# A change to a kernel

A Trainium2 kernel in raw Bass. Each change is traced through the code before it is run; then its result is given, and at the end why.

## The inputs

The reference program's inputs, by name, type and shape:

~~~text
x: float32 [4, 512, 512]
ctx_512: float32 [4, 512, 128]
L0_xattn_W_k: float32 [128, 128]
L0_xattn_b_k: float32 [128]
L0_xattn_ln_gamma: float32 [512]
L0_xattn_ln_beta: float32 [512]
L0_ffn_Wg: float32 [8, 512]
L0_ffn_W1: float32 [8, 352, 512]
L0_ffn_W2: float32 [8, 352, 512]
L0_ffn_W3: float32 [8, 512, 352]
~~~

## The kernel

This version passes the check below. Parts that the changes do not touch are left out, as marked.

~~~python
from contextlib import ExitStack
import numpy as np
import concourse.bass as bass
from concourse import mybir
ALU = mybir.AluOpType
ACT = mybir.ActivationFunctionType
F32, F16, BF16, I32, U32 = mybir.dt.float32, mybir.dt.float16, mybir.dt.bfloat16, mybir.dt.int32, mybir.dt.uint32
AX = mybir.AxisListType
P = 128
B, N, D = 4, 512, 512
C = 128
E, H = 8, 352
T = B * N
TPB = N // P
G = T // P
DC = D // P
HCH = [(0, 128), (128, 128), (256, 96)]
HC = len(HCH)
TOPK = 2
NT = (TOPK * T + E * (P - 1)) // P
# ... lines 21 to 25 left out
WH = W12N // 2
EARLY = 2
# ... lines 28 to 35 stand in the diff
WSCALE = 2.0 ** 15
def wait(eng, sem, value):
    if isinstance(value, int) and value <= 0:
        return
    eng.wait_ge(sem, value)
def build(nc, x, xT, ctxT, wkT, bk, gamma, beta, wgT, w12, w3, out):
    ctx = ExitStack()
    with ctx:
        def sb(name, shape, dt=F32):
            return ctx.enter_context(nc.sbuf_tensor(name, shape, dt))
        def sem(name):
            return ctx.enter_context(nc.semaphore(name))
        bank = [ctx.enter_context(nc.psum_tensor(f"bank{i}", [P, 512], F32)) for i in range(8)]
        n_table = nc.dram_tensor("n_table", [T, ROW], F32, kind="Internal").ap()
        Wp = sb("Wp", [P, (E + 1) * 2 * W12N], F16)
# ... lines 51 to 54 left out
        xT_s = stage[:, 0:DC * N]
# ... lines 56 to 78 left out
        below = sb("below", [P, P], F16)
        ones16 = sb("ones16", [P, P], F16)
        iota = sb("iota", [P, P])
        thr = sb("thr", [P, NTHR])
# ... lines 83 to 88 stand in the diff
        spare_a = sb("spare_a", [P, 2])
        spare_p = sb("spare_p", [1, 16])
        ones = sb("ones", [P, P])
# ... lines 92 to 118 left out
        ssq = sb("ssq", [P, 2])
        vd = sb("vd", [P, 2])
# ... lines 121 to 127 stand in the diff
        wden = sb("wden", [P, G])
        wrow = sb("wrow", [P, G, 4])
        oh = sb("oh", [P, G, TOPK, E], F16)
# ... lines 131 to 135 left out
        pick = sb("pick", [P, TPB * TOPK, E])
        eoff = sb("eoff", [P, TPB, E], F16)
        emask = sb("emask", [P, E])
        ecode = sb("ecode", [P, E])
# ... lines 140 to 146 stand in the diff
        posi = sb("posi", [P, G * TOPK], I32)
        qi = sb("qi", [P, G * TOPK], I32)
        ri = sb("ri", [P, G * TOPK], I32)
        qf = sb("qf", [P, G * TOPK], F16)
        rf = sb("rf", [P, G * TOPK], F16)
        steps8 = sb("steps8", [P, P, TPB * TOPK], F16)
        tok16 = sb("tok16", [P, G, TOPK], F16)
# ... lines 154 to 158 left out
        COLS = TPB * TOPK
        oh_r = xT_s[:, 0:P * COLS].bitcast(F16).rearrange("p (a r c) -> p a r c", r=P, c=COLS)
        oh_c = xT_s[:, P * COLS:2 * P * COLS].bitcast(F16).rearrange("p (a r c) -> p a r c", r=P, c=COLS)
# ... lines 162 to 173 left out
        s_const = sem("s_const")
# ... lines 175 to 178 left out
        s_xT = sem("s_xT")
# ... lines 180 to 192 left out
        s_kvp, s_kv, s_kneg, s_kvc, s_kvjp, s_kvj = [sem(n) for n in ("s_kvp", "s_kv", "s_kneg", "s_kvc", "s_kvjp", "s_kvj")]
        s_Gp, s_G, s_op, s_o, s_ogp, s_prod, s_mp, s_msq, s_kvg = [
            sem(n) for n in ("s_Gp", "s_G", "s_op", "s_o", "s_ogp", "s_prod", "s_mp", "s_msq", "s_kvg")]
        s_dl, s_ed, s_wd, s_w1, s_w2, s_wi = [sem(n) for n in ("s_dl", "s_ed", "s_wd", "s_w1", "s_w2", "s_wi")]
        s_bn, s_mv, s_va, s_al, s_S, s_T, s_L, s_E, s_ei, s_x1 = [
            sem(n) for n in ("s_bn", "s_mv", "s_va", "s_al", "s_S", "s_T", "s_L", "s_E", "s_ei", "s_x1")]
        s_xn, s_sq, s_vd, s_vr, s_rs, s_n, s_nTp, s_nT, s_scp, s_sc, s_top, s_ti = [
            sem(n) for n in ("s_xn", "s_sq", "s_vd", "s_vr", "s_rs", "s_n", "s_nTp", "s_nT", "s_scp", "s_sc", "s_top", "s_ti")]
        s_r = sem("s_r")
        s_oh, s_cs, s_rank, s_cntp, s_pick, s_pos, s_rq, s_rqf, s_ohp, s_ohr, s_ohc, s_tab, s_sel, s_tabT, s_gp, s_et, s_eoff, s_esp, s_jcol = [
            sem(n) for n in ("s_oh", "s_cs", "s_rank", "s_cntp", "s_pick", "s_pos", "s_rq", "s_rqf", "s_ohp", "s_ohr", "s_ohc", "s_tab",
                             "s_sel", "s_tabT", "s_gp", "s_et", "s_eoff", "s_esp", "s_jcol")]
        s_idx = sem("s_idx")
        s_ng = [sem(f"s_ng{i}") for i in range(3)]
# ... lines 207 to 213 stand in the diff
            if all(isinstance(v, int) for _, v in waits):
                return
            if eng is nc.vector or eng.engine == nc.vector.engine:
                eng.memset(spare_v[:, site:site + 1], 0.0)
            else:
                eng.tensor_tensor(spare_p[0:1, site:site + 1], half[0:1, :], half[0:1, :], ALU.add)
# ... lines 220 to 223 left out
        def lead(b, i, k=1):
            return (b, i + k) if i + k < TPB else (b + 1, i + k - TPB)
        def real(b):
            return 0 <= b < B
        def body_slots(b):
            return [(b - 1, TPB - 1)] + [(b, i) for i in range(TPB - 1)]
        def batches(slot):
            for b in range(B + 2):
                for b_, i in body_slots(b)[:1 if b > B else TPB]:
# ... lines 233 to 235 left out
        def score_bank(g):
            return bank[2 + g % 3] if g > G - TPB else bank[7]
# ... lines 238 to 244 stand in the diff
        @block.sync
        def _(eng):
# ... lines 247 to 251 left out
            eng.dma_start(xT_s, xT[0]).then_inc(s_xT, 16)
            for dst, src in ((gam_s[:, :], gamma.to_broadcast([P, N])), (beta_s[:, :], beta.to_broadcast([P, N]))):
# ... lines 254 to 262 left out
            def slot(b, i):
                g = g_of(b, i) + XAHEAD
                if g < G:
                    if g >= G - TPB:
                        eng.wait_ge(s_kvp, g - (G - TPB) + 1)
# ... lines 268 to 276 stand in the diff
                    eng.wait_ge(s_x1, g + 1)
                    eng.dma_start(orows[bass.ds(g, 1)].rearrange("a p d -> (a p) d"), x_s[g]).then_inc(s_xl[g], 16)
                    eng.wait_ge(s_n, g + 1)
# ... lines 280 to 286 stand in the diff
            eng.wait_ge(s_zr, 1)
            eng.dma_start(out[T:T + P, :], zrow[:, :]).then_inc(s_zst, 16)
            router_store(B - 1)
            eng.wait_ge(s_sct, 16 * NT)
        @block.gpsimd
        def _(eng):
            eng.memset(ident[:, :], 0.0).then_inc(s_const, 1)
            eng.memset(below[:, :], 1.0).then_inc(s_const, 1)
            eng.memset(ones[:, :], 1.0).then_inc(s_const, 1)
            eng.memset(half[:, :], -0.5).then_inc(s_const, 1)
            eng.memset(inv_d[:, :], 1.0 / D).then_inc(s_const, 1)
            eng.memset(eps_x[:, :], XEPS).then_inc(s_const, 1)
            eng.memset(guard[:, :], 1e-30).then_inc(s_const, 1)
            eng.wait_ge(s_const, 7)
            eng.affine_select(out=ident[:, :], in_=ident[:, :], compare_op=ALU.not_equal, fill=1.0, base=0,
                              pattern=[[-1, P]], channel_multiplier=1).then_inc(s_const, 1)
            eng.affine_select(out=below[:, :], in_=below[:, :], compare_op=ALU.is_gt, fill=0.0, base=0,
                              pattern=[[1, P]], channel_multiplier=-1).then_inc(s_const, 1)
            eng.memset(ones16[:, :], 1.0).then_inc(s_const, 1)
            eng.memset(zero8[:, :], 0.0).then_inc(s_const, 1)
            for dst, step, n, first, mul in ((iota, 1, P, 0, 0), (thr, P, NTHR, 0, 0), (tok1, P, G, 1, 1), (dump1, 0, 1, T + 1, 1),
                                             (ecode, NTHR, E, 0, 0), (epart, 0, E, 0, 1)):
# ... lines 309 to 318 stand in the diff
                g, k = g_of(b, i), i % 2
                eng.wait_ge(s_va, g + 1)
                wait(eng, s_T, g - 1)
                eng.tensor_tensor(alpha[:, k:k + 1], va[:, k:k + 1], half[:, :], ALU.pow).then_inc(s_al, 1)
            def norm(b, i):
                g, k = g_of(b, i), i % 2
                eng.wait_ge(s_sq, g + 1)
                eng.tensor_tensor(vd[:, k:k + 1], ssq[:, k:k + 1], inv_d[:, :], ALU.mult).then_inc(s_vd, 1)
                eng.wait_ge(s_vd, g + 1)
                eng.tensor_tensor(vr[:, k:k + 1], vd[:, k:k + 1], eps_x[:, :], ALU.add).then_inc(s_vr, 1)
                eng.wait_ge(s_vr, g + 1)
                wait(eng, s_n, g - 1)
                eng.tensor_tensor(rstd[:, k:k + 1], vr[:, k:k + 1], half[:, :], ALU.pow).then_inc(s_rs, 1)
                hold(eng, 0, (s_rs, g + 1), (s_stn[g % 4], 16 * (g // 4)), (s_nTp, g - 3))
                eng.tensor_scalar(n_t[g % 4], x_s[g], xneg[:, k:k + 1], rstd[:, k:k + 1], ALU.add, ALU.mult).then_inc(s_n, 1)
            def gamma_keys(b):
                eng.wait_ge(s_kvc, b + 1)
# ... lines 336 to 341 stand in the diff
                    scale(bn_, in_)
                n = TPB * (b + 1) + i - (TPB - 1)
                if n == 2 * E - 1:
                    eng.wait_ge(s_wmax, 1)
                    eng.tensor_tensor(wrs[:, :], wsum[:, :], half[:, 0:1].to_broadcast([P, E]), ALU.pow).then_inc(s_wrs, 1)
                b1, i1 = lag(b, i, 1)
                if real(b1):
# ... lines 349 to 359 stand in the diff
            eng.wait_ge(s_wst, 16 * B)
            eng.wait_ge(s_zst, 16)
            def gather(t):
# ... lines 363 to 366 left out
                eng.indirect_dma_start(out=ng[t % 3], out_offset=None, in_=n_table,
                                       in_offset=bass.IndirectOffsetOnAxis(ap=gidx[:, t:t + 1], axis=0)).then_inc(s_ng[t % 3], 16)
# ... lines 369 to 372 left out
            eng.tensor_tensor(w3rs[:, :], w3sum[:, :], half[:, 0:1].to_broadcast([P, E]), ALU.pow).then_inc(s_w3r, 1)
# ... lines 374 to 383 left out
        def _(eng):
# ... lines 385 to 391 left out
            def kvj_evac(b):
                eng.wait_ge(s_kvjp, b + 1)
                wait(eng, s_op, b)
                eng.activation(kvj_s[:, :, :].rearrange("p a n -> p (a n)"), bank[1][:, :], ACT.Copy).then_inc(s_kvj, 1)
# ... lines 396 to 406 left out
            def slot(b, i):
# ... lines 408 to 410 left out
                b3, i3 = lag(b, i, 3)
                if real(b3):
                    g = g_of(b3, i3)
# ... lines 414 to 421 stand in the diff
                    wait(eng, s_ei, g - 1)
                    eng.activation(L_s[:, k, :], L_s[:, k, :], ACT.Exp, scale=-1.0, bias=lmin[:, k:k + 1],
                                   accum_out=esum[:, k:k + 1]).then_inc(s_E, 1)
# ... lines 425 to 431 stand in the diff
                    g, k = g_of(b1, i1), i1 % 2
                    eng.wait_ge(s_xn, g + 1)
                    wait(eng, s_vd, g - 1)
                    wait(eng, s_sq, g)
                    eng.activation(junk[:, :], x_s[g], ACT.Square, bias=xneg[:, k:k + 1],
# ... lines 437 to 444 stand in the diff
                if n == 19:
                    w3_square(3)
            def w3_square(k):
# ... lines 448 to 452 left out
                if k > 2:
                    eng.wait_ge(s_x1, G)
                eng.activation(w3junk[k > 2], W3[:, e * W3N:(e + 1) * W3N], ACT.Square, accum_out=w3sq[:, e:e + 1]).then_inc(s_w3q, 1)
            def router_exp(b):
                eng.wait_ge(s_dl, b + 1)
                cols = bass.ds(b * TPB, TPB)
                eng.activation(edl[:, cols], dlt[:, cols], ACT.Exp).then_inc(s_ed, 1)
            def squares(k, h):
                eng.wait_ge(s_w[k], 16)
                wait(eng, s_wq, 2 * k + h)
                eng.activation(wjunk, wst[k][:, h * WH:(h + 1) * WH], ACT.Square,
                               accum_out=wsq[:, k, h:h + 1]).then_inc(s_wq, 1)
# ... lines 465 to 507 left out
            def tile(t):
# ... lines 509 to 527 left out
                if t > 0:
                    eng.wait_ge(s_yp, t)
                    eng.wait_ge(s_wm, t)
# ... lines 531 to 537 stand in the diff
            mT_evac(0)
            w12_high(1, 0)
# ... lines 540 to 545 left out
        def _(eng):
            def centre_keys(b):
                eng.wait_ge(s_kv, b + 1)
                eng.tensor_scalar(kneg[:, :], ksum[:, :], -1.0 / N, None, ALU.mult).then_inc(s_kneg, 1)
                eng.wait_ge(s_kneg, b + 1)
                eng.tensor_scalar(kv_s[:, :], kv_s[:, :], kneg[:, 0:1], None, ALU.add).then_inc(s_kvc, 1)
# ... lines 552 to 555 left out
            def square_in(b):
                eng.wait_ge(s_ogp, b + 1)
                eng.wait_ge(s_o, b + 1)
                wait(eng, s_mp, b)
                eng.tensor_tensor(prod_s[:, :], bank[0][:, :], oT_s[:, :], ALU.mult).then_inc(s_prod, 1)
            def mean_square(b):
                eng.wait_ge(s_mp, b + 1)
                eng.tensor_scalar(msq[:, :], bank[1][:, 0:TPB], N * SEPS * XEPS, None, ALU.add).then_inc(s_msq, 1)
# ... lines 564 to 569 left out
            def scale_in(b, i):
                g, k = g_of(b, i), i % 2
                eng.wait_ge(s_mv, g + 1)
                eng.wait_ge(s_msq, b + 1)
# ... lines 574 to 580 stand in the diff
                eng.wait_ge(s_wi, q + 1)
# ... lines 582 to 598 stand in the diff
                eng.tensor_tensor(pick[:, 0:m * TOPK, :].rearrange("p (g k) e -> p g k e", k=TOPK), oh[:, g0:g0 + m, :, :],
                                  bank[0][:, 0:m * E].rearrange("p (g e) -> p g e", e=E)[:, :, None, :].to_broadcast([P, m, TOPK, E]),
                                  ALU.mult).then_inc(s_pick, 1)
                eng.wait_ge(s_pick, q + 1)
                with nc.allow_low_precision(reason="whole numbers up to 16384"):
                    eng.tensor_reduce(posi[:, cols], pick[:, 0:m * TOPK, :], AX.X, ALU.add).then_inc(s_pos, 1)
                eng.wait_ge(s_pos, q + 1)
                eng.tensor_scalar(ri[:, cols], posi[:, cols], P - 1, None, ALU.bitwise_and).then_inc(s_rq, 1)
                eng.tensor_scalar(qi[:, cols], posi[:, cols], 7, None, ALU.arith_shift_right).then_inc(s_rq, 1)
                eng.wait_ge(s_rq, 2 * q + 1)
                eng.tensor_copy(rf[:, cols], ri[:, cols]).then_inc(s_rqf, 1)
# ... lines 610 to 616 stand in the diff
                shape = [P, P, m * TOPK]
                eng.wait_ge(s_rqf, 2 * q + 1)
                eng.tensor_tensor(oh_r[:, a, :, ring], steps8[:, :, ring], rf[:, None, cols].to_broadcast(shape), ALU.is_equal).then_inc(s_ohp, 1)
                eng.wait_ge(s_rqf, 2 * q + 2)
                eng.tensor_tensor(oh_c[:, a, :, ring], steps8[:, :, ring], qf[:, None, cols].to_broadcast(shape), ALU.is_equal).then_inc(s_ohc, 1)
# ... lines 622 to 637 stand in the diff
                eng.wait_ge(s_wsum, 1)
                eng.tensor_tensor(wsum[:, :], wsum[:, :], guard[:, :], ALU.max).then_inc(s_wmax, 1)
            def weight_scale():
                eng.wait_ge(s_wrs, 1)
                eng.tensor_scalar(wscale[:, :], wrs[:, :], WSCALE, None, ALU.mult).then_inc(s_wsc, 1)
                eng.tensor_scalar(winvh[:, :], wrs[:, :], 2.0 ** 7 / (WSCALE * NSCALE), None, ALU.mult).then_inc(s_winv, 1)
                eng.reciprocal(wrec[:, :], wrs[:, :]).then_inc(s_wrec, 1)
                eng.wait_ge(s_wrec, 1)
                eng.tensor_scalar(winv[:, :], wrec[:, :], 1.0 / (WSCALE * NSCALE), None, ALU.mult).then_inc(s_winv, 1)
            def w12_low(k, h):
# ... lines 648 to 651 left out
                cols = slice(h * WH, (h + 1) * WH)
                high = Wp[:, 2 * k * W12N:(2 * k + 1) * W12N]
                low = Wp[:, (2 * k + 1) * W12N:(2 * k + 2) * W12N]
                eng.scalar_tensor_tensor(low[:, cols], wst[k][:, cols], wscale[:, k:k + 1], high[:, cols],
# ... lines 656 to 667 stand in the diff
                    eng.tensor_tensor_reduce(L_s[:, k, :], L_s[:, k, :], beta_s[:, :], 1.0, 3.0e38, ALU.add, ALU.min,
                                             lmin[:, k:k + 1]).then_inc(s_L, 1)
                b1, i1 = lag(b, i, 1)
                if real(b1):
                    g, k = g_of(b1, i1), i1 % 2
                    eng.wait_ge(s_E, g + 1)
                    eng.reciprocal(einv[:, k:k + 1], esum[:, k:k + 1]).then_inc(s_ei, 1)
# ... lines 675 to 677 left out
                    eng.scalar_tensor_tensor(x_s[g], L_s[:, k, :], einv[:, k:k + 1], x_s[g], ALU.mult, ALU.add,
# ... lines 679 to 699 stand in the diff
                    eng.wait_ge(s_scp, g + 3)
# ... lines 701 to 724 stand in the diff
            eng.memset(spare_v[:, 15:16], 0.0).then_inc(s_ti, 1)
            eng.wait_ge(s_const, NCONST)
            eng.tensor_copy(steps8[:, :, :], iota[:, :, None].to_broadcast([P, P, TPB * TOPK])).then_inc(s_eoff, 1)
            eng.tensor_copy(tok16[:, :, :], tok1[:, :, None].to_broadcast([P, G, TOPK])).then_inc(s_eoff, 1)
            eng.tensor_copy(eoff[:, :, :], ecode[:, None, :].to_broadcast([P, TPB, E])).then_inc(s_eoff, 1)
            eng.tensor_tensor(espread[:, :], epart[:, :], ecode[:, :], ALU.subtract).then_inc(s_esp, 1)
            eng.wait_ge(s_esp, 1)
            eng.tensor_tensor_reduce(espread[:, :], espread[:, :], emask[:, :], 1.0, 0.0, ALU.mult, ALU.add, jcol[:, :]).then_inc(s_jcol, 1)
            centre_keys(0)
            eng.wait_ge(s_gam, 16 * 2)
# ... lines 735 to 750 stand in the diff
            then(eng.tensor_reduce(ntile[:, :], cmp_n[:, :, :], AX.X, ALU.add))
            then(eng.tensor_scalar(ntile[:, :], ntile[:, :], 1.0, None, ALU.max))
            then(eng.tensor_tensor_scan(tend[:, :], ntile[:, :], zero8[:, :], 0.0, ALU.add, ALU.add))
            then(eng.tensor_tensor(start[:, :], tend[:, :], ntile[:, :], ALU.subtract))
# ... lines 755 to 761 stand in the diff
            then(eng.tensor_scalar(tfree[:, 0:NQ], bank[6][:, 0:NQ], 0.0, dump1[:, 0:1], ALU.is_equal, ALU.mult))
            eng.scalar_tensor_tensor(sidx[:, :], bank[6][:, 0:NQ], -1.0, tfree[:, 0:NQ], ALU.add, ALU.add).then_inc(s_idx, 1)
            then(eng.tensor_tensor(cmp_t, iota[:, 0:NQ, None].to_broadcast([P, NQ, E]),
                                   tend[:, None, :].to_broadcast([P, NQ, E]), ALU.is_ge))
            then(eng.tensor_reduce(ecol[:, :], cmp_t, AX.X, ALU.add))
# ... lines 767 to 771 left out
            def w3_scale():
                eng.wait_ge(s_w3r, 1)
                eng.tensor_scalar(w3sc[:, :], w3rs[:, :], WSCALE, None, ALU.mult).then_inc(s_w3sc, 1)
                eng.reciprocal(w3rec[:, :], w3rs[:, :]).then_inc(s_w3rec, 1)
# ... lines 776 to 780 left out
            def w3_low(t, e, c):
                r = t % 2
                eng.wait_ge(s_w3h, HC * t + c + 1)
                eng.scalar_tensor_tensor(w3p[r][:, W3N + c * D:W3N + (c + 1) * D], W3[:, bass.ds(e * W3N + c * D, D)],
                                         w3sc[:, bass.ds(e, 1)], w3p[r][:, c * D:(c + 1) * D], ALU.mult, ALU.subtract).then_inc(s_w3l, 1)
            def low_rows(t):
                if t < NT:
                    eng.wait_ge(s_mT, t + 1)
                    eng.scalar_tensor_tensor(nTm[t % 2][:, D:2 * D], bank[5][:, :], NSCALE, nTm[t % 2][:, 0:D], ALU.mult,
                                             ALU.subtract).then_inc(s_ml, 1)
            def tile(t):
                r = t % 2
                if t < NT:
# ... lines 794 to 796 left out
                    eng.tensor_scalar(wsel[:, :], ng[t % 3][:, D + 2:D + 4], ecol[:, t:t + 1], yinv[:, bass.ds(e, 1)],
                                      ALU.is_equal, ALU.mult).then_inc(s_ws, 1)
                    eng.wait_ge(s_ws, t + 1)
                    wait(eng, s_y, t - 1)
                    eng.tensor_tensor_reduce(wmul[:, :], wsel[:, :], ng[t % 3][:, D:D + 2], 1.0, 0.0, ALU.mult, ALU.add,
                                             wm[:, r:r + 1]).then_inc(s_wm, 1)
                if t > 0:
# ... lines 804 to 812 stand in the diff
                    eng.scalar_tensor_tensor(hid[r], bank[2 + r][:, 0:H], winvh[:, bass.ds(e, 1)], act_a[r], ALU.mult, ALU.mult).then_inc(s_h, 1)
# ... lines 814 to 816 left out
                    w3_low(t, e, 1)
                    w3_low(t, e, 2)
# ... lines 819 to 831 left out
        def _(eng):
            tabled = []
            def warm(moving, times, home=5):
                for _ in range(times):
# ... lines 836 to 853 stand in the diff
                            eng.matmul(bank[0][:, a * E:m * E], ones16[:, :], oh[:, g0:g0 + m - a, k, :], start=False, stop=False,
                                       skip_group_check=True)
                for k in range(TOPK):
                    mm = eng.matmul(bank[0][:, 0:m * E], below[:, :], oh[:, g0:g0 + m, k, :], start=False, stop=(k == TOPK - 1))
# ... lines 858 to 877 stand in the diff
                wait(eng, s_prod, b)
                eng.matmul(bank[0][:, :], wk_s[:, :], ctx_s[:, bass.ds(b * N, N)], start=True, stop=True).then_inc(s_kvp, 1)
            def turn_keys(b):
                eng.wait_ge(s_kvc, b + 1)
                wait(eng, s_msq, b)
                for c in range(TPB):
# ... lines 884 to 891 stand in the diff
                    mm = eng.matmul(bank[0][:, 0:C], kvj_s[:, c, :], kvj_s[:, c, :], start=(c == 0), stop=(c == TPB - 1))
                mm.then_inc(s_Gp, 1)
            def outs(b):
                eng.wait_ge(s_xT, 16 * (b + 1))
                eng.wait_ge(s_kvj, b + 1)
                for c in range(DC):
                    mm = eng.matmul(bank[1][:, :], kvj_s[:, c, :], xT_s[:, c * N:(c + 1) * N], start=(c == 0), stop=(c == DC - 1))
                mm.then_inc(s_op, 1)
            def gram_outs(b):
                eng.wait_ge(s_G, b + 1)
                eng.wait_ge(s_o, b + 1)
                eng.matmul(bank[0][:, :], G_s[:, :], oT_s[:, :], start=True, stop=True).then_inc(s_ogp, 1)
            def squares(b):
                eng.wait_ge(s_prod, b + 1)
                for i in range(TPB):
                    mm = eng.matmul(bank[1][:, i:i + 1], prod_s[:, i * P:(i + 1) * P], ones[:, 0:1], start=True, stop=True)
                mm.then_inc(s_mp, 1)
            def sims(b, i):
                g = g_of(b, i)
                eng.wait_ge(s_o, b + 1)
                eng.wait_ge(s_kvg, b + 1)
                wait(eng, s_T, g - 2)
                eng.matmul(bank[2 + g % 3][:, :], oT_s[:, i * P:(i + 1) * P], kvg_s[:, :], start=True, stop=True).then_inc(s_S, 1)
            def turn_n(b, i):
                if real(b):
# ... lines 917 to 919 left out
                    for c in range(DC):
                        mm = eng.transpose(bank[6][:, c * P:(c + 1) * P], n_t[g % 4][:, c * P:(c + 1) * P], ident[:, :])
                    mm.then_inc(s_nTp, 1)
            def weight_norms(n):
                wait(eng, s_sc, n - 4)
                eng.wait_ge(s_wq, 2 * E)
                eng.matmul(bank[7][:, E:3 * E], ones[:, :], wsq[:, :, :].rearrange("p e h -> p (e h)"), start=True, stop=True).then_inc(s_wqp, 1)
            def router(b, i):
                g = g_of(b, i)
                eng.wait_ge(s_nT, g + 1)
                if score_bank(g) is bank[7]:
                    eng.wait_ge(s_sc, g + 1)
                else:
                    eng.wait_ge(s_T, G)
                for c in range(DC):
                    mm = eng.matmul(score_bank(g)[:, 0:E], nT_s[:, i % 2, c * P:(c + 1) * P], wg_s[:, c, :], start=(c == 0), stop=(c == DC - 1))
                mm.then_inc(s_scp, 1)
# ... lines 937 to 990 stand in the diff
            eng.wait_ge(s_key, 16 * 3)
            keys(0)
            warm(ones16[:, :], 2 * WARM_SLOT)
            turn_keys(0)
            warm(ones16[:, :], WARM_SLOT)
            gram(0)
# ... lines 997 to 1002 stand in the diff
            eng.wait_ge(s_tabT, 1)
            eng.matmul(bank[6][:, 0:NQ], tabT[:, :], sel[:, :], start=True, stop=True).then_inc(s_gp, 1)
            warm(oh[:, :, :, :].rearrange("p g k e -> p (g k e)"), WARM_GATHER, 7)
            def turn_rows(t):
                if t < NT:
                    eng.wait_ge(s_ng[t % 3], 16 * (t // 3 + 1))
                    wait(eng, s_ml, t)
                    for c in range(DC):
                        mm = eng.transpose(bank[5][:, c * P:(c + 1) * P], ng[t % 3][:, c * P:(c + 1) * P], ident[:, :])
                    mm.then_inc(s_mTp, 1)
            def up(e, which, r):
                for c in range(DC):
                    n_high, n_low = [nTm[r][:, k * D + c * P:k * D + (c + 1) * P] for k in range(2)]
                    w_high, w_low = [Wp[:, bass.ds(e * (2 * W12N) + (k * W12N + (2 * c + which) * H), H)] for k in range(2)]
                    for k, (n_, w_) in enumerate(((n_high, w_high), (n_high, w_low), (n_low, w_high))):
                        mm = eng.matmul(bank[2 * which + r][:, 0:H], n_, w_, start=(c == 0 and k == 0),
                                        stop=(c == DC - 1 and k == 2))
                return mm
            def tile(t):
# ... lines 1022 to 1031 left out
                if t > 0:
                    eng.wait_ge(s_h, t)
                    wait(eng, s_hl, t - 1)
                    for c, (h0, n) in enumerate(HCH):
                        mm = eng.transpose(bank[6][0:n, c * P:(c + 1) * P], hid[1 - r][:, h0:h0 + n], ident[:, :])
# ... lines 1037 to 1040 left out
                if t > 0:
# ... lines 1042 to 1045 left out
                    for c, (h0, n) in enumerate(HCH):
                        h_high, h_low = [hT[1 - r][0:n, k, c * P:(c + 1) * P] for k in range(2)]
                        w_high, w_low = [w3p[1 - r][0:n, k * W3N + c * D:k * W3N + (c + 1) * D] for k in range(2)]
                        for k, (h_, w_) in enumerate(((h_high, w_high), (h_low, w_high), (h_high, w_low))):
                            mm = eng.matmul(ybank(t - 1)[:, :], h_, w_, start=(c == 0 and k == 0),
# ... lines 1051 to 1059 left out
def kernel(x, ctx_512, L0_xattn_W_k, L0_xattn_b_k, L0_xattn_ln_gamma, L0_xattn_ln_beta, L0_ffn_Wg, L0_ffn_W1, L0_ffn_W2, L0_ffn_W3):
# ... lines 1061 to 1065 left out
    w1, w2, w3 = np.asarray(L0_ffn_W1), np.asarray(L0_ffn_W2), np.asarray(L0_ffn_W3)
# ... lines 1067 to 1086 left out
~~~

## The check

Each version is built for the chip and then run in the instruction-level simulator with its race detector on. The run must end, and the outputs must be finite and agree with the reference within bounds. A version can fail by a data race, a semaphore race, a deadlock, NaN or inf, wrong values, a read of memory that it has not written, or a refusal by the build. The simulator fills memory that was never written with NaN and refuses most reads of bytes that still belong to an earlier tile. The race detector takes semaphore waits and drains, with what follows from them, as order. Queue order serves between TensorE's matmuls and transposes, except in the row-tile case below; on another engine it does not order a compute instruction's write after an earlier compute instruction's read, whatever the distance. It also counts as data races, when nothing orders them, two engines on one PSUM bank and 32-partition quadrant, reads included; two matmuls from different row tiles of one tiling mode into one bank and quadrant; and two Pool instructions in which different Q7 cores both read or both write the same 16 partitions, the cores being counted from each operand's start partition. A wait on an engine's compute instruction covers its earlier compute instructions. Most reads of SBUF or PSUM bytes last written under another tensor's name are refused, padding included.

## Change 1, to the kernel above

~~~diff
--- before.py
+++ after.py
@@ -28,8 +28,8 @@
 XAHEAD = 6
 W3_ORDER = (4, 5, 6, 7, 0, 1, 2, 3)
 W3_LOAD_SLOT = (8, 10, 11, 12, 13, 14, 15, 16)
-GROUPS = ((0, 4), (4, 4), (8, 4), (12, 3), (15, 1))
-WARM_GATHER = 12
+WARM_GATHER = 20
+WARM_DRAIN = 10
 WARM_SLOT = 12
 WARM_START = 48
 NSCALE = 2.0 ** 10
@@ -83,6 +83,7 @@
         tok1 = sb("tok1", [P, G])
         dump1 = sb("dump1", [P, 1])
         half = sb("half", [P, 1])
+        mone = sb("mone", [P, 1])
         inv_d = sb("inv_d", [P, 1])
         eps_x = sb("eps_x", [P, 1])
         spare_v = sb("spare_v", [1, 16])
@@ -121,7 +122,7 @@
         vr = sb("vr", [P, 2])
         rstd = sb("rstd", [P, 2])
         sc = sb("sc", [P, E])
-        top = sb("top", [P, TPB, 8])
+        top = sb("top", [P, 2 * TPB, 8])
         topi = sb("topi", [P, TPB, 8], U32)
         dlt = sb("dlt", [P, G])
         edl = sb("edl", [P, G])
@@ -140,7 +141,7 @@
         epart = sb("epart", [P, E])
         espread = sb("espread", [P, E])
         jcol = sb("jcol", [P, 1])
-        csum = sb("csum", [P, len(GROUPS), E], F16)
+        csum = sb("csum", [P, B, E], F16)
         qstart = sb("qstart", [P, 1])
         sel = sb("sel", [P, NQ], F16)
         tabT = sb("tabT", [P, P], F16)
@@ -207,7 +208,7 @@
         s_mTp, s_mT, s_ml, s_ap, s_a, s_bp, s_h, s_hTp, s_hT, s_hl, s_yp, s_y, s_ws, s_wm = [
             sem(n) for n in ("s_mTp", "s_mT", "s_ml", "s_ap", "s_a", "s_bp", "s_h", "s_hTp", "s_hT", "s_hl", "s_yp", "s_y", "s_ws", "s_wm")]
         s_sct = sem("s_sct")
-        NCONST = 20
+        NCONST = 21
         def hold(eng, site, *waits):
             for s, v in waits:
                 wait(eng, s, v)
@@ -238,7 +239,7 @@
         def ring_free(eng, q):
             eng.wait_ge(s_eoff, 3)
             eng.wait_ge(s_op, B)
-            wait(eng, s_tab, min(q - 1, 2))
+            wait(eng, s_tab, q - 1)
         def ybank(t):
             return bank[7] if t % 2 else bank[4]
         block = ctx.enter_context(nc.Block())
@@ -268,9 +269,10 @@
                     eng.dma_start(x_s[g], xrows[g]).then_inc(s_xl[g], 16)
                 if i == 1 and real(b - 2):
                     router_store(b - 2)
-                if i == TPB - 1 and real(b + 2) and b >= -1:
-                    eng.wait_ge(s_op, b + 2)
-                    eng.dma_start(xT_s, xT[bass.ds(b + 2, 1)].rearrange("a p n -> p (a n)")).then_inc(s_xT, 16)
+                nxt = 1 if b < 0 else b + 2
+                if (b < 0 or i == 1) and real(nxt):
+                    eng.wait_ge(s_op, nxt)
+                    eng.dma_start(xT_s, xT[bass.ds(nxt, 1)].rearrange("a p n -> p (a n)")).then_inc(s_xT, 16)
                 b1, i1 = lag(b, i, 1)
                 if real(b1):
                     g = g_of(b1, i1)
@@ -280,7 +282,7 @@
                     eng.dma_start(nrows[bass.ds(g, 1), :, 0:D].rearrange("a p d -> (a p) d"), n_t[g % 4]).then_inc(s_stn[g % 4], 16)
             def router_store(b):
                 eng.wait_ge(s_w2, b + 1)
-                eng.wait_ge(s_wi, len(GROUPS) if b == B - 1 else b + 1)
+                eng.wait_ge(s_wi, b + 1)
                 eng.dma_start(nrows[bass.ds(b * TPB, TPB), :, D:ROW].rearrange("g p k -> p g k"),
                               wrow[:, bass.ds(b * TPB, TPB), :]).then_inc(s_wst, 16)
             batches(slot)
@@ -309,10 +311,11 @@
                 eng.iota(dst[:, :], [[step, n]], base=first, channel_multiplier=mul,
                          allow_small_or_imprecise_dtypes=True).then_inc(s_const, 1)
             eng.memset(emask[:, :], 1.0).then_inc(s_const, 1)
-            eng.wait_ge(s_const, 18)
+            eng.memset(mone[:, :], -1.0).then_inc(s_const, 1)
+            eng.wait_ge(s_const, 19)
             eng.affine_select(out=emask[:, :], in_=emask[:, :], compare_op=ALU.is_ge, fill=0.0, base=0,
                               pattern=[[-NTHR, E]], channel_multiplier=1).then_inc(s_const, 1)
-            eng.wait_ge(s_const, 19)
+            eng.wait_ge(s_const, 20)
             eng.affine_select(out=emask[:, :], in_=emask[:, :], compare_op=ALU.is_ge, fill=0.0, base=NTHR - 1,
                               pattern=[[NTHR, E]], channel_multiplier=-1).then_inc(s_const, 1)
             def scale(b, i):
@@ -336,6 +339,21 @@
                 wait(eng, s_ngam, 2)
                 wait(eng, s_S, TPB * b)
                 eng.tensor_tensor(kvg_s[:, :], kv_s[:, :], gam_s[:, :], ALU.mult).then_inc(s_kvg, 1)
+            def router_gap(b):
+                cols = bass.ds(b * TPB, TPB)
+                eng.wait_ge(s_ti, TPB * (b + 1) + 1)
+                pair = slice(b % 2 * TPB, (b % 2 + 1) * TPB)
+                eng.tensor_tensor(dlt[:, cols], top[:, pair, 1], top[:, pair, 0], ALU.subtract).then_inc(s_dl, 1)
+            def router_weights(b):
+                cols = bass.ds(b * TPB, TPB)
+                eng.wait_ge(s_ed, b + 1)
+                eng.tensor_tensor(wden[:, cols], edl[:, cols], ones[:, 0:TPB], ALU.add).then_inc(s_wd, 1)
+                eng.wait_ge(s_wd, b + 1)
+                w1 = wrow[:, cols, 0:1].rearrange("p g a -> p (g a)")
+                w2 = wrow[:, cols, 1:2].rearrange("p g a -> p (g a)")
+                eng.tensor_tensor(w1, wden[:, cols], mone[:, 0:1].to_broadcast([P, TPB]), ALU.pow).then_inc(s_w1, 1)
+                eng.wait_ge(s_w1, b + 1)
+                eng.tensor_tensor(w2, edl[:, cols], w1, ALU.mult).then_inc(s_w2, 1)
             def slot(b, i):
                 bn_, in_ = lead(b, i)
                 if real(bn_):
@@ -349,11 +367,17 @@
                     norm(b1, i1)
                 if i == 1 and real(b + 1):
                     gamma_keys(b + 1)
+                if i == 0 and real(b - 2):
+                    router_gap(b - 2)
+                if i == 1 and real(b - 2):
+                    router_weights(b - 2)
                 if n == 17:
                     eng.wait_ge(s_mp, B)
                     eng.memset(zrow[:, :], 0.0).then_inc(s_zr, 1)
             gamma_keys(0)
             batches(slot)
+            router_gap(B - 1)
+            router_weights(B - 1)
             eng.wait_ge(s_idx, 1)
             for i in range(4):
                 eng.wait_ge(s_stn[i], 16 * G // 4)
@@ -414,8 +438,6 @@
                     eng.wait_ge(s_nTp, g + 1)
                     eng.wait_ge(s_scp, g + 1)
                     eng.activation(nT_s[:, i3 % 2, :], bank[6][:, :], ACT.Copy).then_inc(s_nT, 1)
-                if i == 0 and real(b - 2):
-                    router_exp(b - 2)
                 if real(b):
                     g, k = g_of(b, i), i % 2
                     eng.wait_ge(s_L, g + 1)
@@ -425,7 +447,9 @@
                 bn_, in_ = lead(b, i)
                 if real(bn_):
                     scaled(bn_, in_)
-                if i == 2 and real(b + 1):
+                if i == 0 and real(b + 1):
+                    kvj_evac(b + 1)
+                if i == 1 and real(b + 1):
                     o_evac(b + 1)
                 b1, i1 = lag(b, i, 1)
                 if real(b1):
@@ -437,8 +461,8 @@
                                    accum_out=ssq[:, k:k + 1]).then_inc(s_sq, 1)
                 if i == 3 and real(b + 2):
                     kv_evac(b + 2)
-                if i == 0 and real(b + 1):
-                    kvj_evac(b + 1)
+                if i == 0 and real(b - 2):
+                    router_exp(b - 2)
                 if n == 18:
                     w12_high(0, 0)
                     w12_high(0, 1)
@@ -531,7 +555,7 @@
                     wait(eng, s_sct, 16 * (t - 2))
                     eng.activation(ym[1 - r], ybank(t - 1)[:, :], ACT.Copy, scale=wm[:, 1 - r:2 - r]).then_inc(s_y, 1)
             eng.wait_ge(s_et, 1)
-            eng.wait_ge(s_tab, len(GROUPS))
+            eng.wait_ge(s_tab, B)
             eng.wait_ge(s_winv, 2)
             for g in range(G - TPB, G):
                 eng.wait_ge(s_xl[g], 32)
@@ -574,7 +598,7 @@
                 wait(eng, s_al, g - 1)
                 eng.tensor_scalar(va[:, k:k + 1], mv[:, k, 1:2], N * SEPS, msq[:, i:i + 1], ALU.mult, ALU.add).then_inc(s_va, 1)
             def classes(q):
-                g0, m = GROUPS[q]
+                g0, m = q * TPB, TPB
                 i0 = g0 % TPB
                 eng.wait_ge(s_ti, g0 + m + 1)
                 eng.tensor_copy(wrow[:, g0:g0 + m, 2:4], topi[:, i0:i0 + m, 0:2]).then_inc(s_wi, 1)
@@ -582,17 +606,12 @@
                 eng.tensor_tensor(oh[:, g0:g0 + m, :, :], wrow[:, g0:g0 + m, 2:4, None].to_broadcast([P, m, TOPK, E]),
                                   iota[:, None, None, 0:E].to_broadcast([P, m, TOPK, E]), ALU.is_equal).then_inc(s_oh, 1)
             def class_sums(q):
-                g0, m = GROUPS[q]
+                g0 = q * TPB
                 eng.wait_ge(s_oh, q + 1)
-                with nc.allow_low_precision(reason="whole numbers up to 32"):
-                    eng.tensor_reduce(csum[:, q, :], oh[:, 0:g0 + m, :, :].rearrange("p g k e -> p e (g k)"), AX.X, ALU.add).then_inc(s_cs, 1)
-            def router(b):
-                cols = bass.ds(b * TPB, TPB)
-                eng.wait_ge(s_ti, TPB * (b + 1) + 1)
-                eng.tensor_tensor(dlt[:, cols], top[:, :, 1],
-                                  top[:, :, 0], ALU.subtract).then_inc(s_dl, 1)
+                with nc.allow_low_precision(reason="whole numbers up to 8"):
+                    eng.tensor_reduce(csum[:, q, :], oh[:, g0:g0 + TPB, :, :].rearrange("p g k e -> p e (g k)"), AX.X, ALU.add).then_inc(s_cs, 1)
             def places(q):
-                g0, m = GROUPS[q]
+                g0, m = q * TPB, TPB
                 cols = slice(g0 * TOPK, (g0 + m) * TOPK)
                 eng.wait_ge(s_rank, q + 1)
                 wait(eng, s_pos, q)
@@ -610,7 +629,7 @@
                 eng.wait_ge(s_rq, 2 * q + 2)
                 eng.tensor_copy(qf[:, cols], qi[:, cols]).then_inc(s_rqf, 1)
             def columns(q):
-                g0, m = GROUPS[q]
+                g0, m = q * TPB, TPB
                 i0, a = g0 % TPB * TOPK, g0 // TPB % 2
                 ring_free(eng, q)
                 cols, ring = slice(g0 * TOPK, (g0 + m) * TOPK), slice(i0, i0 + m * TOPK)
@@ -622,16 +641,6 @@
                 eng.wait_ge(s_ohp, q + 1)
                 eng.tensor_tensor(oh_r[:, a, :, ring], oh_r[:, a, :, ring],
                                   tok16[:, g0:g0 + m, :].rearrange("p g k -> p (g k)")[:, None, :].to_broadcast(shape), ALU.mult).then_inc(s_ohr, 1)
-            def router_weights(b):
-                cols = bass.ds(b * TPB, TPB)
-                eng.wait_ge(s_ed, b + 1)
-                eng.tensor_scalar(wden[:, cols], edl[:, cols], 1.0, None, ALU.add).then_inc(s_wd, 1)
-                eng.wait_ge(s_wd, b + 1)
-                w1 = wrow[:, cols, 0:1].rearrange("p g a -> p (g a)")
-                w2 = wrow[:, cols, 1:2].rearrange("p g a -> p (g a)")
-                eng.reciprocal(w1, wden[:, cols]).then_inc(s_w1, 1)
-                eng.wait_ge(s_w1, b + 1)
-                eng.tensor_tensor(w2, edl[:, cols], w1, ALU.mult).then_inc(s_w2, 1)
             def weight_sums():
                 eng.wait_ge(s_wqp, 1)
                 eng.tensor_reduce(wsum[:, :], bank[7][:, E:3 * E].rearrange("p (e h) -> p e h", h=2), AX.X, ALU.add).then_inc(s_wsum, 1)
@@ -656,12 +665,11 @@
                                          ALU.mult, ALU.subtract).then_inc(s_lo, 1)
             def slot(b, i):
                 if i == 3 and real(b + 1):
-                    square_in(b + 1)
+                    mean_square(b + 1)
                 bn_, in_ = lead(b, i)
                 if real(bn_):
                     x_stats(bn_, in_)
-                    if i < TPB - 1:
-                        scale_in(bn_, in_)
+                    scale_in(bn_, in_)
                 if real(b):
                     g, k = g_of(b, i), i % 2
                     hold(eng, 4, (s_T, g + 1), (s_E, g - 1))
@@ -679,21 +687,17 @@
                                              accum_out=xsum[:, k:k + 1]).then_inc(s_x1, 1)
                     eng.wait_ge(s_x1, g + 1)
                     eng.tensor_scalar(xneg[:, k:k + 1], xsum[:, k:k + 1], -1.0 / D, None, ALU.mult).then_inc(s_xn, 1)
-                if i == TPB - 1 and real(bn_):
-                    mean_square(bn_)
-                    scale_in(bn_, in_)
                 if i == 2 and real(b + 1):
+                    square_in(b + 1)
+                if i == 1 and real(b + 1):
                     gram_copy(b + 1)
                 n = TPB * (b + 1) + i - (TPB - 1)
                 if n == 2 * E:
                     weight_scale()
-                if i == 0 and real(b - 2):
-                    router_weights(b - 2)
                 if i == 3 and real(b + 2):
                     centre_keys(b + 2)
-                if n == 20:
-                    places(3)
-                    columns(3)
+                if n == 18:
+                    columns(2)
                 b3, i3 = lag(b, i, 4)
                 if real(b3):
                     g = g_of(b3, i3)
@@ -701,24 +705,19 @@
                     eng.wait_ge(s_ti, g + 1)
                     eng.tensor_copy(sc[:, :], score_bank(g)[:, 0:E]).then_inc(s_sc, 1)
                     hold(eng, 5, (s_sc, g + 2))
-                    eng.max(top[:, i3, :], sc[:, :]).then_inc(s_top, 1)
+                    wait(eng, s_dl, b3 - 1)
+                    eng.max(top[:, g % (2 * TPB), :], sc[:, :]).then_inc(s_top, 1)
                     hold(eng, 6, (s_top, g + 1))
-                    eng.max_index(topi[:, i3, :], top[:, i3, :], sc[:, :]).then_inc(s_ti, 1)
-                    for q, (g0, m) in enumerate(GROUPS):
-                        if g == g0 + m - 1:
-                            classes(q)
-                            if q + 1 < len(GROUPS):
-                                class_sums(q)
+                    eng.max_index(topi[:, i3, :], top[:, g % (2 * TPB), :], sc[:, :]).then_inc(s_ti, 1)
                     if i3 == 3:
-                        router(b3)
+                        classes(b3)
+                        class_sums(b3)
                 if n == 2 * E - 2:
                     weight_sums()
-                if i == 0 and 1 < b < B:
-                    places(b - 2)
-                if n == 18:
-                    places(2)
-                if n in (11, 14, 18):
-                    columns((n - 11) // 3 if n < 18 else 2)
+                if n in (12, 14, 17):
+                    places((n - 12) // 2)
+                if n in (13, 15):
+                    columns((n - 13) // 2)
             eng.memset(spare_v[:, 12:13], 0.0).then_inc(s_scp, 1)
             eng.memset(spare_v[:, 13:14], 0.0).then_inc(s_scp, 1)
             eng.memset(spare_v[:, 14:15], 0.0).then_inc(s_sc, 1)
@@ -735,16 +734,15 @@
             eng.tensor_scalar(gam_s[:, :], gam_s[:, :], -1.0, None, ALU.mult).then_inc(s_ngam, 1)
             eng.tensor_scalar(beta_s[:, :], beta_s[:, :], -1.0, None, ALU.mult).then_inc(s_ngam, 1)
             gram_copy(0)
+            square_in(0)
             batches(slot)
             steps = [0]
             def then(ins):
                 steps[0] += 1
                 ins.then_inc(s_r, 1)
                 eng.wait_ge(s_r, steps[0])
-            last = len(GROUPS) - 1
-            router_weights(B - 1)
-            places(last)
-            columns(last)
+            places(B - 1)
+            columns(B - 1)
             eng.wait_ge(s_cntp, 1)
             then(eng.tensor_tensor(cmp_n[:, :, :], bank[1][:, 0:E, None].to_broadcast([P, E, NTHR]),
                                    thr[:, None, :].to_broadcast([P, E, NTHR]), ALU.is_gt))
@@ -755,7 +753,7 @@
             eng.wait_ge(s_jcol, 1)
             then(eng.tensor_tensor_reduce(espread[:, :], start[:, :], emask[:, :], 1.0, 0.0, ALU.mult, ALU.add, qstart[:, :]))
             eng.tensor_scalar(sel[:, :], iota[:, 0:NQ], jcol[:, 0:1], qstart[:, 0:1], ALU.subtract, ALU.is_equal).then_inc(s_sel, 1)
-            eng.wait_ge(s_tab, len(GROUPS))
+            eng.wait_ge(s_tab, B)
             eng.tensor_copy(tabT[:, :], bank[5][:, 0:P]).then_inc(s_tabT, 1)
             eng.wait_ge(s_gp, 1)
             eng.tensor_scalar(gidx[:, :], bank[6][:, 0:NQ], -1.0, 0.0, ALU.add, ALU.max).then_inc(s_idx, 1)
@@ -804,9 +802,9 @@
                     eng.wait_ge(s_hT, t)
                     eng.tensor_tensor(hT[1 - r][:, 1, :], bank[6][:, 0:HC * P], hT[1 - r][:, 0, :], ALU.subtract).then_inc(s_hl, 1)
                 if t < NT:
-                    w3_low(t, e, 0)
                     if t == 0:
                         low_rows(1)
+                    w3_low(t, e, 0)
                     eng.wait_ge(s_a, t + 1)
                     eng.wait_ge(s_bp, t + 1)
                     wait(eng, s_hTp, t - 1)
@@ -836,18 +834,16 @@
                     eng.matmul(bank[home][:, P:P + moving.shape[-1]], ones16[:, :], moving, start=home != 5 or not tabled, stop=True,
                                skip_group_check=True)
             def rank(q):
-                g0, m = GROUPS[q]
+                g0, m = q * TPB, TPB
                 eng.wait_ge(s_eoff, 3)
                 eng.wait_ge(s_oh, q + 1)
                 wait(eng, s_cs, q)
-                eng.wait_ge(s_kv, B)
-                if q > 0:
-                    eng.wait_ge(s_prod, B)
-                    eng.wait_ge(s_pick, q)
+                eng.wait_ge(s_prod, B)
+                wait(eng, s_pick, q)
                 eng.matmul(bank[0][:, 0:m * E], ones16[:, :], eoff[:, 0:m, :].rearrange("p a e -> p (a e)"), start=True, stop=False)
                 for a in range(m):
-                    if q > 0:
-                        eng.matmul(bank[0][:, a * E:(a + 1) * E], ones16[:, :], csum[:, q - 1, :], start=False, stop=False,
+                    for earlier in range(q):
+                        eng.matmul(bank[0][:, a * E:(a + 1) * E], ones16[:, :], csum[:, earlier, :], start=False, stop=False,
                                    skip_group_check=True)
                     for k in range(TOPK):
                         if a > 0:
@@ -858,20 +854,18 @@
                 mm.then_inc(s_rank, 1)
             def counts():
                 eng.wait_ge(s_msq, B)
-                eng.wait_ge(s_cs, len(GROUPS) - 1)
-                eng.wait_ge(s_oh, len(GROUPS))
-                eng.matmul(bank[1][:, 0:E], ones16[:, :], csum[:, len(GROUPS) - 2, :], start=True, stop=False)
-                for k in range(TOPK):
-                    mm = eng.matmul(bank[1][:, 0:E], ones16[:, :], oh[:, G - 1, k, :], start=False, stop=(k == TOPK - 1))
+                eng.wait_ge(s_cs, B)
+                for q in range(B):
+                    mm = eng.matmul(bank[1][:, 0:E], ones16[:, :], csum[:, q, :], start=(q == 0), stop=(q == B - 1))
                 mm.then_inc(s_cntp, 1)
             def table(q):
-                g0, m = GROUPS[q]
+                g0, m = q * TPB, TPB
                 i0, a = g0 % TPB * TOPK, g0 // TPB % 2
                 eng.wait_ge(s_ohc, q + 1)
                 eng.wait_ge(s_ohr, q + 1)
                 for c in range(m * TOPK):
                     mm = eng.matmul(bank[5][:, 0:P], oh_c[:, a, :, i0 + c], oh_r[:, a, :, i0 + c], start=(q == 0 and c == 0),
-                                    stop=(q == len(GROUPS) - 1 and c == m * TOPK - 1), skip_group_check=True)
+                                    stop=(q == B - 1 and c == m * TOPK - 1), skip_group_check=True)
                 tabled.append(q)
                 mm.then_inc(s_tab, 1)
             def keys(b):
@@ -884,8 +878,6 @@
                     mm = eng.transpose(bank[1][:, c * C:(c + 1) * C], kv_s[:, c * P:(c + 1) * P], ident[:, :])
                 mm.then_inc(s_kvjp, 1)
             def gram(b):
-                if b == B - 1:
-                    eng.wait_ge(s_pick, 1)
                 eng.wait_ge(s_kvj, b + 1)
                 eng.wait_ge(s_kv, b + 1)
                 for c in range(TPB):
@@ -937,54 +929,52 @@
             def drain(n):
                 if n == 17:
                     router(B - 1, 0)
+                    rank(2)
+                    warm(ones16[:, :], WARM_DRAIN)
                     turn_n(B - 1, 2)
                     router(B - 1, 1)
                 if n == 18:
-                    rank(2)
                     router(B - 1, 2)
                     turn_n(B - 1, 3)
                 if n == 19:
                     table(1)
-                    rank(3)
                     router(B - 1, 3)
                 if n == 20:
                     table(2)
-                    rank(4)
+                    rank(3)
                     counts()
                     table(3)
-                    table(4)
             def slot(b, i):
                 n = TPB * (b + 1) + i - (TPB - 1)
                 if b >= B:
                     drain(n)
                     return
-                if i == 3 and real(b + 1):
-                    squares(b + 1)
                 if n == 2 * E - 2:
                     weight_norms(n)
                 if n == 2 * E - 1:
                     eng.wait_ge(s_wsum, 1)
+                if i == 3 and real(b + 2):
+                    keys(b + 2)
+                if i == 2 and real(b + 1):
+                    gram_outs(b + 1)
                 b3, i3 = lag(b, i, 4)
                 if real(b3):
                     router(b3, i3)
-                if i == 0 and b > 1:
-                    rank(b - 2)
-                ba, ia = lead(b, i, 2)
-                if real(ba) and i != 2:
-                    sims(ba, ia)
-                if i == 3 and real(b + 2):
-                    keys(b + 2)
                 if i == 0 and real(b + 1):
                     turn_keys(b + 1)
+                ba, ia = lead(b, i, 2)
+                if real(ba):
+                    sims(ba, ia)
+                if n in (12, 14):
+                    rank((n - 12) // 2)
                 warm(ones16[:, :], WARM_SLOT)
                 turn_n(*lag(b, i, 2))
-                if i == 1 and real(b + 1):
+                if i == 0 and real(b + 1):
                     gram(b + 1)
                     outs(b + 1)
                 if i == 2 and real(b + 1):
-                    gram_outs(b + 1)
-                    sims(ba, ia)
-                if n == 13:
+                    squares(b + 1)
+                if n == 16:
                     table(0)
             eng.wait_ge(s_const, NCONST)
             warm(ones16[:, :], WARM_START)
@@ -997,6 +987,7 @@
             outs(0)
             gram_outs(0)
             sims(0, 0)
+            squares(0)
             eng.wait_ge(s_cin, 16 * 2)
             batches(slot)
             eng.wait_ge(s_sel, 1)
~~~

### Trace

1. The diff in order.
 - Constants: `GROUPS` goes, `WARM_GATHER` becomes 20, `WARM_DRAIN` is new.
 - Buffers: `mone` [P,1] is new, `top` gets 8 columns, `csum` has B rows, `NCONST` is 21. `ring_free` waits `s_tab` ≥ q-1.
 - Sync: later xT loads move to i == 1; `router_store` waits `s_wi` ≥ b+1.
 - Pool: `mone` memset, shifted `s_const` waits, `router_gap` and `router_weights`.
 - ACT: `kvj_evac`, `o_evac` and `router_exp` change place.
 - Vector: `mean_square`, `square_in`, `gram_copy`, `scale_in`, `places` and `columns` move; the router arithmetic leaves; `low_rows(1)` goes before `w3_low`.
 - PE: `rank`, `counts` and `table` per batch; `gram`, `outs`, `gram_outs`, `squares` move earlier.

2. Slots. `body_slots` gives (-1,3), (0,0) … (4,3), with n = 4b+i+1, so n runs from 0 to 20. Lag 4 means slot (b,i) handles (b-1,i).

3. Constants. The `s_const` count is 7 memsets, 2 selects (9), 2 memsets (11), 6 iotas (17), emask 18, mone 19, selects 20 and 21. The waits for 19 and 20 are full counts of what precedes them, and Pool reads `mone` after its own wait for 19, so different Q7 cores cannot matter. `NCONST` = 21 agrees.

4. Router arithmetic on Pool. `router_gap(b)` waits `s_ti` ≥ 4(b+1)+1; the memset of column 15 supplies the extra 1, so all four `max_index` of the batch are done. `router_exp` waits `s_dl`, `router_weights` waits `s_ed`, then `s_wd`, `s_w1`. The operands are SBUF fp32, legal for GpSimd, and `pow` with a broadcast column is already used for `wrs`. The result 1/(1+edl) equals the old reciprocal. Vector writes `wrow` columns 2:4 and Pool 0:2, disjoint bytes; the store waits for both `s_w2` and `s_wi`.

5. Does `max` overwrite `top` while Pool reads it? Batch 2 (g=8) writes column 0, last read by `router_gap(0)`, which is `s_dl` = 1; `wait(eng, s_dl, b3 - 1)` asks for 1. Batch 3 asks for 2. Pool issues gap 0 at n=9 and gap 1 at n=13, while Vector needs them at n=13 and n=17, so there is no cycle. `topi` is protected because `classes` waits for its own `s_wi` before the next `max_index`.

6. Class sums. `csum[q]` is now one batch's sum of 8 terms. `rank(q)` adds every earlier `csum` over the four column groups, after a `start=True` matmul over all 32 columns; `wait(eng, s_cs, q)` covers them. `counts` adds all four with one start and one stop, after `s_cs` ≥ 4. Totals agree with the old cumulative form. The reduction is inside `allow_low_precision`.

7. Bank 0. `keys(b)` waits `s_prod` ≥ b; `gram` waits `s_kv`; `gram_outs` waits `s_G`; `square_in` waits `s_ogp`. Could `rank(0)` at n=12 collide, now that `gram` has no `s_pick` wait? `rank` waits `s_prod` ≥ 4; `gram_outs(3)` is at (2,2), n=11, and `square_in(3)` at Vector n=11. No `keys` or `gram` follows. Later ranks wait `s_pick` ≥ q. The bank changes hands cleanly.

8. Bank 1 for batch b+1: `turn_keys` at (b,0) waits `s_msq` ≥ b+1, and `mean_square(b)` ran at (b-1,3). `outs` waits `s_kvj`; `squares` at (b,2) waits `s_prod`, and `square_in` itself waited `s_o`, so the `o_evac` read is over. `counts` waits `s_msq` ≥ 4.

9. `msq` has one buffer. At (b,3) `mean_square(b+1)` writes it after `scale_in(b,3)` read it at (b,2). Vector order alone is no order. Between them, slot (b,2) does `eng.wait_ge(s_x1, g + 1)` on a later Vector instruction, which covers the read. The first batch has no earlier reader.

10. Deadlock in the moved pipeline, for b=0. PE (0,0): `turn_keys(1)` needs `centre_keys(1)` at Vector (-1,3) and `mean_square(0)`, which needs the preamble's `squares(0)` and `square_in(0)`. Those need `gram_outs(0)`, issued before. ACT (0,0) evacuates kvj, PE then runs `gram(1)` and `outs(1)`; `gram_copy(1)` and `o_evac(1)` follow at (0,1), `gram_outs(1)`, `square_in(1)`, `squares(1)` at (0,2), `mean_square(1)` at (0,3). Each wait points backwards or to an earlier place in the same slot. Sync: xT[1] after `s_op` 1, xT[2] at (0,1) after `s_op` 2, xT[3] at (1,1) after `s_op` 3; `outs(3)` runs at n=9. No cycle.

11. `oT_s`. `outs(b+1)` moved from (b,1), after `sims(b,3)`, to (b,0), before it. So `s_op` no longer covers `sims(b,3)`, which reads `oT_s`, when `o_evac(b+1)` writes it. Does `o_evac` wait `s_S` ≥ 4(b+1)? Its lines are left out. `gamma_keys` carries that wait for `kvg_s` explicitly. With such a wait there is no cycle: PE (b,1) does not need that evacuation. The printed lines do not settle it.

12. The tail. `places` at n=12, 14, 17 follow `rank` 0, 1, 2 at the same n; `columns` at 13, 15, 18. `rank(2)` at n=17 needs `classes(2)` at n=16. `columns(2)` reuses ring half 0 and waits `s_tab` ≥ 1, `table(0)` at n=16; `columns(3)` waits 2, `table(1)` at n=19. PE n=20 does `table(2)`, `rank(3)`, `counts`, `table(3)`; four `s_tab` increments match the waits for B. The ring overlays `xT_s`: `s_op` ≥ 4 precedes `columns(0)`.

13. Bank 5 and the new warm. At n=17 `tabled` holds 0, so `start` is False and the table's bits survive; the columns are P to 2P. As the Trainium skill's PSUM page states, a matmul without `first_mm` clears no bits. `WARM_GATHER` only repeats.

14. `low_rows(1)` before `w3_low(0, e, 0)`: it waits `s_mT` ≥ 2, and both stood next to each other before. `turn_rows(1)` needs only `s_ml` 1. No printed line makes `mT_evac(1)` wait for `s_w3l`.

15. Forecast. Every new wait in print resolves, and the sums keep their values. The riskiest printed access is the second use of `top`, closed by `wait(eng, s_dl, b3 - 1)`. The remaining doubt is the `oT_s` reuse of step 11, a possible data race if the unseen `o_evac` relies on `s_op`. A pass is the likelier result.

Verdict before the run: it passes the check (chance of passing: 71 in 100).

### Result

The version passed the check.

## Why change 1 passed

A near version failed with a data race:

~~~text
RaceCondition: Single-core race (core 0)
READ(top) without proper synchronization with prior op WRITE(top) which is DVE instruction #118, but this READ is only synchronized with DVE instructions through #116.
Prior Instruction I-3569 : DVE Max wait:S[s_sc]>=6 out=[dt.float32@top_set:[[32, 128], [1, 8]]] in=[dt.float32@sc_set:[[8, 128], [1, 8]]]  update:S[s_top]++1
Current Instruction I-313 :  PL TensorTensor wait:S[s_ti]>=5 out=[dt.float32@dlt_set:[[16, 128], [1, 4]]] in=[dt.float32@top_set+1:[[32, 128], [8, 4]], dt.float32@top_set:[[32, 128], [8, 4]]] op=AluOpType.subtract  update:S[s_dl]++1
~~~

From that version to this one:

~~~diff
--- before.py
+++ after.py
@@ -123,5 +123,5 @@
         rstd = sb("rstd", [P, 2])
         sc = sb("sc", [P, E])
-        top = sb("top", [P, TPB, 8])
+        top = sb("top", [P, 2 * TPB, 8])
         topi = sb("topi", [P, TPB, 8], U32)
         dlt = sb("dlt", [P, G])
@@ -343,5 +343,6 @@
                 cols = bass.ds(b * TPB, TPB)
                 eng.wait_ge(s_ti, TPB * (b + 1) + 1)
-                eng.tensor_tensor(dlt[:, cols], top[:, :, 1], top[:, :, 0], ALU.subtract).then_inc(s_dl, 1)
+                pair = slice(b % 2 * TPB, (b % 2 + 1) * TPB)
+                eng.tensor_tensor(dlt[:, cols], top[:, pair, 1], top[:, pair, 0], ALU.subtract).then_inc(s_dl, 1)
             def router_weights(b):
                 cols = bass.ds(b * TPB, TPB)
@@ -705,7 +706,8 @@
                     eng.tensor_copy(sc[:, :], score_bank(g)[:, 0:E]).then_inc(s_sc, 1)
                     hold(eng, 5, (s_sc, g + 2))
-                    eng.max(top[:, i3, :], sc[:, :]).then_inc(s_top, 1)
+                    wait(eng, s_dl, b3 - 1)
+                    eng.max(top[:, g % (2 * TPB), :], sc[:, :]).then_inc(s_top, 1)
                     hold(eng, 6, (s_top, g + 1))
-                    eng.max_index(topi[:, i3, :], top[:, i3, :], sc[:, :]).then_inc(s_ti, 1)
+                    eng.max_index(topi[:, i3, :], top[:, g % (2 * TPB), :], sc[:, :]).then_inc(s_ti, 1)
                     if i3 == 3:
                         classes(b3)
~~~

The riskiest place is `top`, which Vector writes with `eng.max` and Pool now reads in `router_gap`. Two waits and the doubled buffer keep it right. `eng.wait_ge(s_ti, TPB * (b + 1) + 1)` orders the read after the batch's writes. `wait(eng, s_dl, b3 - 1)` orders a later write after the read: with eight columns selected by `g % (2 * TPB)`, batch 2 reuses batch 0's columns and waits for `s_dl` 1, and batch 3 waits for 2.

The near version had four columns, `top[:, i3, :]`, and no `s_dl` wait. The message pairs `router_gap(0)`, waiting `S[s_ti]>=5` and reading four columns from the start of `top`, with a `Max` waiting `S[s_sc]>=6`. From `hold(eng, 5, (s_sc, g + 2))`, that is g = 4, batch 1's first token group, writing column 0 again. The Pool read is synchronized with Vector only through #116, and the `Max` is #118. Nothing ordered the two.

In the passing version g = 4 writes column 4, outside the columns that `router_gap(0)` reads. The rule comes from the message and the stated check: accesses by two engines to the same bytes, at least one of them a write, need order from semaphore waits or drains. Before the change the subtraction ran on Vector, the engine that also writes `top`, and its `router(b3)` call stood before the next batch's `max`.

On a chip. No chip run of this version is shown, and a pass in the simulator leaves that open.

The trace in hindsight. Step 5 decided it: the doubled `top` and the `s_dl` wait close the reuse, and its counts 1 and 2 are right. One word is too strong: step 14 says that `turn_rows(1)` needs only `s_ml` 1, but the printed code also waits for the gather, `s_ng[1]`; this does not change the outcome. Step 11 rested on left-out lines of `o_evac`; the pass settles that the checker found no race on `oT_s` in this version, without showing which line orders it. Step 14 rested partly on the unprinted part of the ACT `tile`, and the pass settles that no deadlock arose there. The trace did not say that four columns without the wait would race at g = 4, nor that the eight columns remove that race: in batch 1 `wait(eng, s_dl, b3 - 1)` asks for 0, and the wait matters only from batch 2.

To carry over. When a read moves from the engine that writes a small reused buffer to another engine, check that the next write of the same columns waits for the read's semaphore, and count which batch first reuses them.
